# A change to a kernel

A Trainium2 kernel in raw Bass for eight cores. Each change is traced through the code before it is run; then its result is given, and at the end why.

## The inputs

From the reference program:

~~~python
kernel_name = 'mk_prb_d1_jaxref_1024_e9edbc'
def setup_inputs(seed: int = 0):
    np.random.seed(seed)
    _w = jnp.asarray
    def _L0_attn_setup():
        import jax, jax.numpy as jnp
        import numpy as np
        import math
        B, T, DIM = (4, 2048, 1024)
        N_HEADS, HEAD_DIM = (8, 128)
        WINDOW = 16
        EPS = 1e-06
        NEG = -1000000000.0
        def _alibi_slopes(n_heads):
            r = 2.0 ** (-8.0 / n_heads)
            return jnp.asarray([r ** i for i in range(n_heads)], dtype=jnp.float32)
        def _rms_norm(x, w, eps):
            var = jnp.mean(jnp.square(x), axis=-1, keepdims=True)
            return x * jax.lax.rsqrt(var + eps) * w
        key = jax.random.key(seed)
        ks = jax.random.split(key, 7)
        s = 1.0 / math.sqrt(DIM)
        return {'x': jax.random.normal(ks[0], (B, T, DIM), dtype=jnp.float32), 'wq': jax.random.normal(ks[1], (DIM, N_HEADS * HEAD_DIM), dtype=jnp.float32) * s, 'wk': jax.random.normal(ks[2], (DIM, N_HEADS * HEAD_DIM), dtype=jnp.float32) * s, 'wv': jax.random.normal(ks[3], (DIM, N_HEADS * HEAD_DIM), dtype=jnp.float32) * s, 'wo': jax.random.normal(ks[4], (N_HEADS * HEAD_DIM, DIM), dtype=jnp.float32) * s, 'q_norm_w': jnp.ones((N_HEADS * HEAD_DIM,), dtype=jnp.float32), 'k_norm_w': jnp.ones((N_HEADS * HEAD_DIM,), dtype=jnp.float32)}
    _L0_attn_in = _L0_attn_setup()
    def _L0_ffn_setup():
        import jax, jax.numpy as jnp
        import numpy as np
        B, S, H, F, E = (8, 2048, 1024, 4096, 8)
        INIT_LAMBDA = 0.2
        key = jax.random.key(seed)
        ks = jax.random.split(key, 12)
        std = 0.02
        return {'hidden_states': jax.random.normal(ks[0], (B, S, H), jnp.float32), 'gate_w1': jax.random.normal(ks[1], (H, H), jnp.float32) * 0.01, 'gate_b1': jnp.zeros((H,), jnp.float32), 'gate_w2': jax.random.normal(ks[2], (E, H), jnp.float32) * 0.01, 'gate_b2': jnp.full((E,), INIT_LAMBDA, jnp.float32), 'W1': jax.random.normal(ks[3], (F, H), jnp.float32) * std, 'b1': jax.random.normal(ks[4], (F,), jnp.float32) * std, 'W2': jax.random.normal(ks[5], (H, F), jnp.float32) * std, 'b2': jax.random.normal(ks[6], (H,), jnp.float32) * std, 'TW1': jax.random.normal(ks[7], (E, F, H), jnp.float32) * std, 'Tb1': jax.random.normal(ks[8], (E, F), jnp.float32) * std, 'TW2': jax.random.normal(ks[9], (E, H, F), jnp.float32) * std, 'Tb2': jax.random.normal(ks[10], (E, H), jnp.float32) * std}
    _L0_ffn_in = _L0_ffn_setup()
    _d = {
        "L0_attn_x": _L0_attn_in["x"],
        "L0_attn_wq": _L0_attn_in["wq"],
        "L0_attn_wk": _L0_attn_in["wk"],
        "L0_attn_wv": _L0_attn_in["wv"],
        "L0_attn_wo": _L0_attn_in["wo"],
        "L0_attn_q_norm_w": _L0_attn_in["q_norm_w"],
        "L0_attn_k_norm_w": _L0_attn_in["k_norm_w"],
        "L0_ffn_gate_w1": _L0_ffn_in["gate_w1"],
        "L0_ffn_gate_b1": _L0_ffn_in["gate_b1"],
        "L0_ffn_gate_w2": _L0_ffn_in["gate_w2"],
        "L0_ffn_gate_b2": _L0_ffn_in["gate_b2"],
        "L0_ffn_W1": _L0_ffn_in["W1"],
        "L0_ffn_b1": _L0_ffn_in["b1"],
        "L0_ffn_W2": _L0_ffn_in["W2"],
        "L0_ffn_b2": _L0_ffn_in["b2"],
        "L0_ffn_TW1": _L0_ffn_in["TW1"],
        "L0_ffn_Tb1": _L0_ffn_in["Tb1"],
        "L0_ffn_TW2": _L0_ffn_in["TW2"],
        "L0_ffn_Tb2": _L0_ffn_in["Tb2"],
    }
    _x0 = _d["L0_attn_x"]
    _d["L0_attn_x"] = jax.random.normal(jax.random.fold_in(jax.random.key(seed), 1), (4, 4096, 1024), dtype=_x0.dtype)
    del _x0
    return _d
~~~

## The kernel

This version passes the check below. Parts that the changes do not touch are left out, as marked.

~~~python
import math
import numpy as np
import ml_dtypes
from contextlib import ExitStack
import concourse.bass as bass
import concourse.mybir as mybir
from concourse.bass_utils import run_bass_kernel_spmd
F32 = mybir.dt.float32
BF16 = mybir.dt.bfloat16
AF = mybir.ActivationFunctionType
ALU = mybir.AluOpType
AX = mybir.AxisListType
BF = ml_dtypes.bfloat16
B, T, D = 4, 4096, 1024
OWN = 2048
NH, HD = 8, 128
FF = 4096
E = 8
NEG = -1e9
HALO = 16
XC = OWN + HALO
QB = 112
NB = 19
NU = 2 * NB
NX = 33
C_QW, C_KW, C_GB1, C_GW2, C_GB2, C_B1, C_TB1, C_B2, C_TB2, C_EPS = 0, 8, 16, 24, 88, 96, 128, 384, 392, 456
NCF = 460
B_ID, B_ONE, B_AL, B_AL0 = 0, 128, 256, 1280
NCB = 2304
S_ST, S_MV, S_LN, S_RS, S_HS, S_HB, S_PR, S_GR, S_G, S_MB1, S_MB2, S_NM, S_Z, S_RZ = (
    0, 72, 84, 90, 96, 160, 168, 232, 240, 248, 280, 288, 304, 320)
NSM = 336
def block_rows(b):
    return QB if b < NB - 1 else OWN - QB * (NB - 1)
def build_program():
    nc = bass.Bass("TRN2", target_bir_lowering=False, dynamic_dma_scratch_size=2048)
    def din(name, shape, dtype=F32):
        return nc.dram_tensor(name, list(shape), dtype, kind="ExternalInput").ap()
    x_d = din("x", (T, D))
    xh_d = din("xh", (HALO, D))
    xt_d = din("xt", (D, OWN))
    gw_d = din("gw", (8, 128, D))
    wq_d = din("wq", (8, 128, D))
    wk_d = din("wk", (8, 128, D))
    wv_d = din("wv", (2, 128, 4096))
    wo_d = din("wo", (8, 128, D))
    s1_d = din("s1", (16, 9, 128, 2048))
# ... lines 48 to 51 left out
    out_d = nc.dram_tensor("out", [D, OWN], F32, kind="ExternalOutput").ap()
    stack = ExitStack()
    def sb(name, cols, dtype=BF16):
        return stack.enter_context(nc.sbuf_tensor(name, [128, cols], dtype))[:]
    cf = sb("cf_s", NCF, F32)
    onesf = sb("onesf_s", 128, F32)
    cb = sb("cb_s", NCB)
    sm = sb("small", NSM, F32)
    XN = sb("xn", 8 * XC)
    A = [sb("baseA", 4096), sb("baseB", 4096)]
    R = [sb("ring0", 4096), sb("ring1", 4096), sb("ring2", 4096)]
    WQ = sb("wq_s", 8192)
    WK = sb("wk_s", 8192)
    WV = sb("wv_s", 8192)
    QY = sb("qy", 8 * OWN)
    KH = sb("kh", 8 * XC)
    GM = sb("gm", 10240)
    T1 = sb("tmp1", 4096)
    psb = [stack.enter_context(nc.psum_tensor("ps%d" % i, [128, 512], F32))[:] for i in range(8)]
    ps4 = [None, None]
    ident = cb[:, B_ID:B_ID + 128]
    ones = cb[:, B_ONE:B_ONE + 128]
    xn3 = XN.rearrange("p (k t) -> p k t", t=XC)
    qy3 = QY.rearrange("p (h t) -> p h t", t=OWN)
    kh3 = KH.rearrange("p (h t) -> p h t", t=XC)
# ... lines 77 to 85 left out
    OFF_RING = {3: 5, 4: 3, 5: 4, 6: 6, 7: 7, 8: 8, 12: 5, 13: 3, 14: 4, 15: 6, 19: 5, 20: 3, 21: 4,
                25: 9, 26: 10, 30: 9, 31: 10, 35: 9, 36: 10, 40: 9, 41: 10,
                48: 11, 49: 12, 53: 11, 54: 12, 58: 11, 59: 12, 63: 11, 67: 11, 71: 11, 75: 11}
    ON_RING = [n for n in range(128) if n not in OFF_RING]
    SLOT1 = [OFF_RING[n] if n in OFF_RING else (ON_RING.index(n) - len(ON_RING)) % 3 for n in range(128)]
    def before1(n):
        held = [k for k in range(n) if SLOT1[k] == SLOT1[n]]
        return held[-1] if held else None
    def turn1(n):
        return SLOT1[:n + 1].count(SLOT1[n])
    def block1(n):
        return slots1[SLOT1[n]]
# ... lines 98 to 112 left out
    FIVE = 80
    def slot2(n):
        return n % 4 if n < FIVE else (n - FIVE + 4) % 5
    SLOT2 = [slot2(n) for n in range(256)]
    def before2(n):
        held = [k for k in range(n) if SLOT2[k] == SLOT2[n]]
        return held[-1] if held else None
    def turn2(n):
        return SLOT2[:n + 1].count(SLOT2[n])
    wo = [WQ[:, 6144:7168], WQ[:, 7168:8192]]
    sq = [T1[:, i * 512:(i + 1) * 512] for i in range(2)]
    sqh = T1[:, 1024:1152]
    rl = T1[:, 1280:1312].bitcast(F32)
    rbh = T1[:, 1312:1344].bitcast(F32)
    rb = [T1[:, 1536:2560].bitcast(F32), T1[:, 2560:3584].bitcast(F32)]
    vt = [WQ[:, i * 512:(i + 1) * 512] for i in range(4)]
    pr = [WQ[:, 2048 + i * 512: 2048 + (i + 1) * 512] for i in range(4)]
    pt = [WQ[:, 4096 + i * 448: 4096 + (i + 1) * 448] for i in range(3)]
    names = (["d_x%d" % i for i in range(6)] + ["d_gw%d" % i for i in range(8)]
             + ["d_cf", "d_id", "d_cb", "d_wq", "d_wk", "d_wv", "d_base0", "d_base1"]
             + ["d_blk%d" % i for i in range(13)]
             + ["d_b20", "d_b21"] + ["d_s2%d" % i for i in range(5)]
             + ["d_xr%d" % i for i in range(4)] + ["d_st%d" % i for i in range(4)] + ["d_wo0", "d_wo1"]
             + ["v_st", "v_ag", "v_xn", "v_hb", "v_pr", "v_gr", "v_g", "v_mb", "v_merge", "v_kh", "v_khs",
                "v_scale", "v_max", "v_rz", "v_prob", "v_ptc", "v_out",
                "a_ln", "a_rs", "a_tr", "a_relu", "a_proj", "a_sq", "a_sqh", "a_lnh", "a_rbh", "a_ln1", "a_rb",
                "a_vt", "a_exp", "a_y", "a_gelu",
                "t_tr", "t_gate", "t_g", "t_proj", "t_kh", "t_ssqh", "t_ssq", "t_v", "t_s", "t_pt", "t_y",
                "t_f1", "t_f2", "t_fin"])
    S = {n: stack.enter_context(nc.semaphore(n)) for n in names}
    def c(i, n=1):
        return cf[:, i:i + n]
    def s(i, n=1):
        return sm[:, i:i + n]
    def gate_cols(ch):
        return xn3[:, :, HALO + 512 * ch: HALO + 512 * (ch + 1)] if ch < 4 else xo[ch % 2]
    def x_rows(i):
        return 128 if i < 32 else HALO
    LN_ORDER = list(range(16)) + [32] + list(range(16, 32))
    AFTER = {t: k for k, t in enumerate(LN_ORDER)}
    GW_FIRST = {8: 5}
    def load_block1(q, n):
        p, e = n // 8, n % 8
        if e == 0 and p >= 2:
            q.wait_ge(S["v_merge"], 8 * (p - 1))
            q.dma_start(out=base1[p % 2], in_=s1_d[p, 0]).then_inc(S["d_base%d" % (p % 2)], 16)
        if 3 <= n < 6:
            q.wait_ge(S["v_xn"], (30, 32, 33)[n - 3])
        if n in (25, 26):
            q.wait_ge(S["t_proj"], 32)
        if n in (48, 49):
            q.wait_ge(S["t_ssq"], 8)
        if n == 6:
            q.wait_ge(S["t_tr"], NX)
        if before1(n) is not None:
            q.wait_ge(S["v_merge"], before1(n) + 1)
        q.dma_start(out=block1(n), in_=s1_d[p, 1 + e]).then_inc(S["d_blk%d" % SLOT1[n]], 16)
    def sync_prog(q):
        q.dma_start(out=cb[:, 0:256], in_=cb_d[:, 0:256]).then_inc(S["d_id"], 16)
        for k, t in enumerate(LN_ORDER):
            if k == 1:
                q.dma_start(out=cf, in_=cf_d).then_inc(S["d_cf"], 16)
            if k in GW_FIRST:
                q.wait_ge(S["d_gw%d" % GW_FIRST[k]], 16)
            if k >= 6:
                q.wait_ge(S["v_xn"], k - 5)
            src = x_d[t * 128:(t + 1) * 128, :] if t < 32 else xh_d
            q.dma_start(out=xs[k % 6][0:x_rows(t), :], in_=src).then_inc(S["d_x%d" % (k % 6)], 16)
# ... lines 181 to 191 left out
        for g in range(32):
            if g < 2:
                q.wait_ge(S["v_merge"], 120)
            else:
                q.wait_ge(S["v_merge"], 128 + 8 * (g - 1))
            q.dma_start(out=base2[g % 2], in_=s2_d[g, 0]).then_inc(S["d_b2%d" % (g % 2)], 16)
            for e in range(8):
                n = 8 * g + e
                if n < 2:
                    q.wait_ge(S["v_merge"], 126)
                elif n < 4:
                    q.wait_ge(S["v_merge"], 128)
                elif n == FIVE:
                    q.wait_ge(S["t_f1"], 28)
                else:
                    q.wait_ge(S["v_merge"], 128 + before2(n) + 1)
                q.dma_start(out=ring2[SLOT2[n]], in_=s2_d[g, 1 + e]).then_inc(S["d_s2%d" % SLOT2[n]], 16)
    def gpsimd_prog(q):
        q.wait_ge(S["d_x2"], 16)
        for o in range(8):
            q.dma_start(out=gw[:, o * 1024:(o + 1) * 1024], in_=gw_d[o]).then_inc(S["d_gw%d" % o], 16)
        for h in range(8):
            q.wait_ge(S["v_xn"], 6 + h)
            q.dma_start(out=WQ[:, h * 1024:(h + 1) * 1024], in_=wq_d[h]).then_inc(S["d_wq"], 16)
        for h in range(8):
            q.wait_ge(S["v_xn"], 15 + h)
            q.dma_start(out=WK[:, h * 1024:(h + 1) * 1024], in_=wk_d[h]).then_inc(S["d_wk"], 16)
        for hf in range(2):
            for k in range(4):
                q.wait_ge(S["v_xn"], 25 + 4 * hf + k)
                q.dma_start(out=WV[:, hf * 4096 + k * 1024: hf * 4096 + (k + 1) * 1024],
                            in_=wv_d[hf][:, k * 1024:(k + 1) * 1024]).then_inc(S["d_wv"], 16)
        for ht in range(8):
            if ht < 2:
# ... lines 226 to 229 left out
    def merge1(v, n):
        p, e = n // 8, n % 8
        if e == 0:
            v.wait_ge(S["d_base%d" % (p % 2)], 16 * (p // 2 + 1))
        v.wait_ge(S["d_blk%d" % SLOT1[n]], 16 * turn1(n))
        if n == 0:
            v.wait_ge(S["v_g"], 1)
        else:
            v.wait_ge(S["v_merge"], n)
        dst = base1[p % 2]
        if e == 7:
            dst = m1[p]
            if p == 5:
                v.wait_ge(S["t_ssq"], 8)
            if p == 11:
                v.wait_ge(S["t_v"], NU)
            if p == 12:
                v.wait_ge(S["t_y"], NU)
        v.scalar_tensor_tensor(dst, block1(n), s(S_G + e), base1[p % 2],
                               op0=ALU.mult, op1=ALU.add).then_inc(S["v_merge"], 1)
    def merge2(v, n):
        g, e = n // 8, n % 8
        if e == 0:
            v.wait_ge(S["d_b2%d" % (g % 2)], 16 * (g // 2 + 1))
        v.wait_ge(S["d_s2%d" % SLOT2[n]], 16 * turn2(n))
        v.wait_ge(S["v_merge"], 128 + n)
        dst = base2[g % 2]
        if e == 7:
            dst = m2[g % NM2]
            if g in (4, 5):
                v.wait_ge(S["t_s"], NU)
            if g in (6, 7):
                v.wait_ge(S["t_f1"], 24)
            if g >= NM2:
                v.wait_ge(S["t_f2"], g - NM2 + 1)
        v.scalar_tensor_tensor(dst, ring2[SLOT2[n]], s(S_G + e), base2[g % 2],
                               op0=ALU.mult, op1=ALU.add).then_inc(S["v_merge"], 1)
    def ln_stats(v, k):
        t = LN_ORDER[k]
        rows, j = x_rows(t), k % 6
        v.wait_ge(S["d_x%d" % j], 16 * (k // 6 + 1))
        src = xs[j]
        for hf in range(2):
            v.bn_stats(sm[0:rows, S_ST + j * 12 + hf * 6: S_ST + j * 12 + (hf + 1) * 6],
                       src[0:rows, hf * 512:(hf + 1) * 512]).then_inc(S["v_st"], 1)
        v.wait_ge(S["v_st"], 2 * (k + 1))
        v.bn_aggr(sm[0:rows, S_MV + 2 * j: S_MV + 2 * j + 2],
                  sm[0:rows, S_ST + j * 12: S_ST + (j + 1) * 12]).then_inc(S["v_ag"], 1)
    def ln_norm(v, k):
        t = LN_ORDER[k]
        rows, j = x_rows(t), k % 6
        v.wait_ge(S["a_rs"], k + 1)
        if k >= 4:
            v.wait_ge(S["t_tr"], k - 3)
        v.tensor_scalar(xnb[k % 4][0:rows, :], xs[j][0:rows, :], sm[0:rows, S_MV + 2 * j: S_MV + 2 * j + 1],
                        sm[0:rows, S_RS + j: S_RS + j + 1],
                        op0=ALU.subtract, op1=ALU.mult).then_inc(S["v_xn"], 1)
    def scale_rows(v, r):
        is_k, ch = r // 4, r % 4
        v.wait_ge(S["a_rb"], r + 1)
        for hf in range(2):
            if is_k:
                dst = kh3[:, 4 * hf:4 * hf + 4, HALO + 512 * ch: HALO + 512 * (ch + 1)]
            else:
                dst = qy3[:, 4 * hf:4 * hf + 4, 512 * ch: 512 * (ch + 1)]
            v.tensor_tensor(dst, dst, rb[r % 2].unsqueeze(1).to_broadcast([128, 4, 512]),
                            op=ALU.mult).then_inc(S["v_scale"], 1)
    OUT_AFTER = (8, 11, 14, 17, 21, 25, 29, 31)
    def merge_biases(v):
        v.tensor_copy(s(S_MB1, 32), c(C_B1, 32)).then_inc(S["v_mb"], 1)
        v.tensor_copy(s(S_MB2, 8), c(C_B2, 8)).then_inc(S["v_mb"], 1)
        for e in range(E):
            v.wait_ge(S["v_mb"], 2 * e + 1)
            v.scalar_tensor_tensor(s(S_MB1, 32), c(C_TB1 + 32 * e, 32), s(S_G + e), s(S_MB1, 32),
                                   op0=ALU.mult, op1=ALU.add).then_inc(S["v_mb"], 1)
            v.wait_ge(S["v_mb"], 2 * e + 2)
            v.scalar_tensor_tensor(s(S_MB2, 8), c(C_TB2 + 8 * e, 8), s(S_G + e), s(S_MB2, 8),
                                   op0=ALU.mult, op1=ALU.add).then_inc(S["v_mb"], 1)
    def vector_prog(v):
        v.wait_ge(S["d_cf"], 16)
        ln_stats(v, 0)
        for k in range(NX):
            if k + 1 < NX:
                ln_stats(v, k + 1)
            ln_norm(v, k)
        v.wait_ge(S["a_relu"], 64)
        v.tensor_reduce(s(S_HB, 8), s(S_HS, 64).rearrange("p (o c) -> p o c", c=8), AX.X, ALU.add).then_inc(S["v_hb"], 1)
        v.wait_ge(S["v_hb"], 1)
        v.tensor_tensor(s(S_PR, 64).rearrange("p (o e) -> p o e", e=8), c(C_GW2, 64).rearrange("p (o e) -> p o e", e=8),
                        s(S_HB, 8).unsqueeze(2).to_broadcast([128, 8, 8]), op=ALU.mult).then_inc(S["v_pr"], 1)
        v.wait_ge(S["t_g"], 1)
        v.tensor_reduce(s(S_GR, 8), psb[6][:, 0:64].rearrange("p (o e) -> p e o", e=8), AX.X, ALU.add).then_inc(S["v_gr"], 1)
        v.wait_ge(S["v_gr"], 1)
        v.scalar_tensor_tensor(s(S_G, 8), s(S_GR, 8), 1.0 / T, c(C_GB2, 8),
                               op0=ALU.mult, op1=ALU.add).then_inc(S["v_g"], 1)
        n = 0
        for r in range(8):
            for _ in range((8, 6, 6, 5, 5, 4, 4, 5)[r]):
                merge1(v, n)
                n += 1
            scale_rows(v, r)
            if r == 4:
                v.wait_ge(S["v_merge"], 22)
                v.wait_ge(S["a_sqh"], 1)
                v.tensor_tensor(kh3[:, :, 0:HALO], psb[6][:, 0:128].rearrange("p (h t) -> p h t", t=HALO),
                                c(C_KW, 8).unsqueeze(2).to_broadcast([128, 8, HALO]),
                                op=ALU.mult).then_inc(S["v_kh"], 1)
                v.wait_ge(S["a_rbh"], 1)
                v.wait_ge(S["v_kh"], 1)
                v.tensor_tensor(kh3[:, :, 0:HALO], kh3[:, :, 0:HALO],
                                rbh.unsqueeze(1).to_broadcast([128, 8, HALO]), op=ALU.mult).then_inc(S["v_khs"], 1)
            if r == 5:
                merge_biases(v)
        for i in range(NU + 2):
            if i < NU:
                b = i // 2
                nq = block_rows(b)
                nk = nq + HALO
                v.wait_ge(S["t_s"], i + 1)
                if i >= 4:
                    v.wait_ge(S["a_exp"], 4 * (i - 3))
                v.tensor_reduce(sm[0:nq, S_NM + 4 * (i % 4): S_NM + 4 * (i % 4) + 4],
                                psb[2 + i % 2].rearrange("p (h t) -> p h t", t=128)[0:nq, :, 0:nk],
                                AX.X, ALU.max, negate=True).then_inc(S["v_max"], 1)
                merge1(v, n)
                n += 1
# ... lines 356 to 358 left out
                v.wait_ge(S["a_exp"], 4 * (i + 1))
                v.reciprocal(rz, z).then_inc(S["v_rz"], 1)
                v.wait_ge(S["v_rz"], i + 1)
                v.tensor_tensor(pv, pv, rz.unsqueeze(2).to_broadcast([nq, 4, nk]),
                                op=ALU.mult).then_inc(S["v_prob"], 1)
            if i >= 2:
                j = i - 2
# ... lines 366 to 387 left out
    def ln_rstd(a, k):
        t = LN_ORDER[k]
        rows, j = x_rows(t), k % 6
        a.wait_ge(S["v_ag"], k + 1)
        a.activation(sm[0:rows, S_LN + j: S_LN + j + 1], sm[0:rows, S_MV + 2 * j + 1: S_MV + 2 * j + 2], AF.Ln,
                     bias=cf[0:rows, C_EPS:C_EPS + 1]).then_inc(S["a_ln"], 1)
        a.wait_ge(S["a_ln"], k + 1)
        a.activation(sm[0:rows, S_RS + j: S_RS + j + 1], sm[0:rows, S_LN + j: S_LN + j + 1], AF.Exp,
                     scale=-0.5).then_inc(S["a_rs"], 1)
    def turn(a, k):
        t = LN_ORDER[k]
        a.wait_ge(S["t_tr"], k + 1)
        bank = psb[k % 2].bitcast(BF16)
        if t == 32:
            dst, src = xn3[:, :, 0:HALO], bank[:, 0:128].rearrange("p (k t) -> p k t", t=HALO)
        else:
            src = bank.rearrange("p (k t) -> p k t", t=128)
            dst = gate_cols(t // 4)[:, :, (t % 4) * 128:(t % 4 + 1) * 128]
            if t >= 24:
                a.wait_ge(S["t_gate"], 8 * (t // 4 - 1))
        a.activation(dst, src, AF.Copy).then_inc(S["a_tr"], 1)
    def scalar_prog(a):
        a.preload_act_table_set("natural_log_exp_and_others")
# ... lines 411 to 417 left out
        for ch in range(8):
            for o in range(8):
# ... lines 420 to 427 left out
                k = 8 * ch + o
                a.wait_ge(S["t_gate"], k + 1)
                bank = psb[2 + k % 4]
                a.activation(bank, bank, AF.Relu, bias=c(C_GB1 + o),
                             accum_out=s(S_HS + o * 8 + ch)).then_inc(S["a_relu"], 1)
        k = 0
        for r in range(8):
            is_k, ch = r // 4, r % 4
            if r == 4:
                a.wait_ge(S["v_merge"], 22)
            for h in range(8):
                a.wait_ge(S["t_proj"], k + 1)
                bank = psb[k % 4]
                if is_k:
                    dst = kh3[:, h, HALO + 512 * ch: HALO + 512 * (ch + 1)]
                else:
                    dst = qy3[:, h, 512 * ch: 512 * (ch + 1)]
                a.activation(sq[k % 2], bank, AF.Square, scale=1.0 / 32.0).then_inc(S["a_sq"], 1)
                a.activation(dst, bank, AF.Copy, scale=c((C_KW if is_k else C_QW) + h)).then_inc(S["a_proj"], 1)
                k += 1
                if k == 34:
                    a.wait_ge(S["t_kh"], 1)
                    a.activation(sqh, psb[6][:, 0:128], AF.Square, scale=1.0 / 32.0).then_inc(S["a_sqh"], 1)
                if k == 37:
                    a.wait_ge(S["t_ssqh"], 1)
                    a.activation(rl, psb[7][:, 0:HALO], AF.Ln, bias=c(C_EPS + 1)).then_inc(S["a_lnh"], 1)
                    a.wait_ge(S["a_lnh"], 1)
                    a.activation(rbh, rl, AF.Exp, scale=-0.5).then_inc(S["a_rbh"], 1)
            a.wait_ge(S["t_ssq"], r + 1)
            sums = psb[4 + r % 2]
            a.activation(sums, sums, AF.Ln, bias=c(C_EPS + 1)).then_inc(S["a_ln1"], 1)
            a.wait_ge(S["a_ln1"], r + 1)
            if r >= 2:
                a.wait_ge(S["v_scale"], 2 * (r - 1))
            if is_k:
                a.activation(rb[r % 2], sums, AF.Exp, scale=-0.5).then_inc(S["a_rb"], 1)
            else:
                a.activation(rb[r % 2], sums, AF.Exp, scale=-0.5, bias=c(C_EPS + 2)).then_inc(S["a_rb"], 1)
        a.wait_ge(S["v_merge"], 42)
        for i in range(NU + 3):
            if i < NU:
                nq = block_rows(i // 2)
                nk = nq + HALO
                a.wait_ge(S["v_max"], i + 1)
                if i >= 4:
                    a.wait_ge(S["t_pt"], i - 3)
                for j in range(4):
                    a.activation(pr[i % 4][0:nq, j * 128: j * 128 + nk], psb[2 + i % 2][0:nq, j * 128: j * 128 + nk],
                                 AF.Exp, bias=sm[0:nq, S_NM + 4 * (i % 4) + j: S_NM + 4 * (i % 4) + j + 1],
                                 accum_out=sm[0:nq, S_Z + 4 * (i % 4) + j: S_Z + 4 * (i % 4) + j + 1]
                                 ).then_inc(S["a_exp"], 1)
                a.wait_ge(S["t_v"], i + 1)
                a.activation(vt[i % 4][0:nk, :], psb[i % 2][0:nk, :], AF.Copy).then_inc(S["a_vt"], 1)
            if i >= 3:
                j = i - 3
                b, hf = j // 2, j % 2
                nq = block_rows(b)
                a.wait_ge(S["t_y"], j + 1)
                a.activation(qy3[:, 4 * hf:4 * hf + 4, QB * b: QB * b + nq],
                             psb[6 + j % 2][:, 0:448].rearrange("p (h t) -> p h t", t=QB)[:, :, 0:nq],
                             AF.Copy).then_inc(S["a_y"], 1)
        a.preload_act_table(AF.Gelu_apprx_tanh)
        a.wait_ge(S["v_mb"], 18)
        for f in range(24):
            a.wait_ge(S["t_f1"], f + 1)
# ... lines 493 to 497 left out
        for ch in range(4):
# ... lines 499 to 502 left out
        def load_x(ht, ch):
            a.dma_start(out=xr[ch], in_=xt_d[ht * 128:(ht + 1) * 128, ch * 512:(ch + 1) * 512]
                        ).then_inc(S["d_xr%d" % ch], 16)
        for ch in range(4):
# ... lines 507 to 516 left out
        for ch in range(4):
            a.wait_ge(S["d_st%d" % ch], 16 * 8)
    def turn_tile(t_, k):
        t = LN_ORDER[k]
        rows = x_rows(t)
        t_.wait_ge(S["v_xn"], k + 1)
        if k >= 2:
            t_.wait_ge(S["a_tr"], k - 1)
        bank = psb[k % 2].bitcast(BF16)
        for kt in range(8):
            mm = t_.transpose(bank[:, kt * rows:(kt + 1) * rows], xnb[k % 4][0:rows, kt * 128:(kt + 1) * 128],
                              ident[0:rows, 0:rows])
        mm.then_inc(S["t_tr"], 1)
    def f1_weights(f):
        return m1[f // 2][:, (f % 2) * 1024:(f % 2 + 1) * 1024]
    def attn_values(t_, i):
        b, hf = i // 2, i % 2
        nq = block_rows(b)
        nk = nq + HALO
        if i >= 2:
            t_.wait_ge(S["a_vt"], i - 1)
        else:
            t_.wait_ge(S["a_proj"], 61 + i)
        for kt in range(8):
            mm = t_.matmul(psb[i % 2][0:nk, :], xn3[:, kt, QB * b: QB * b + nk],
                           WV[:, hf * 4096 + kt * 512: hf * 4096 + (kt + 1) * 512], start=(kt == 0), stop=(kt == 7))
        mm.then_inc(S["t_v"], 1)
        if i >= 2:
            t_.wait_ge(S["a_exp"], 4 * (i - 1))
        else:
            t_.wait_ge(S["a_proj"], 63 + i)
        t_.wait_ge(S["v_scale"], 8 + 2 * ((QB * b + nq - 1) // 512 + 1))
        al = (B_AL0 if b == 0 else B_AL) + hf * 512
        pS = psb[2 + i % 2]
        t_.matmul(pS[0:nq, :], ident[0:nq, 0:nq], cb[0:nq, al:al + 512], start=True, stop=False)
        for j in range(4):
            h = 4 * hf + j
            mm = t_.matmul(pS[0:nq, j * 128: j * 128 + nk], qy3[:, h, QB * b: QB * b + nq],
                           kh3[:, h, QB * b: QB * b + nk], start=False, stop=(j == 3))
        mm.then_inc(S["t_s"], 1)
    def attn_turn(t_, i):
        nq = block_rows(i // 2)
        nk = nq + HALO
        t_.wait_ge(S["v_prob"], i + 1)
        if i >= 2:
            t_.wait_ge(S["v_ptc"], i - 1)
        else:
            t_.wait_ge(S["a_rb"], 7 + i)
        bank = psb[4 + i % 2].bitcast(BF16)
        for j in range(4):
            mm = t_.transpose(bank[0:nk, j * QB: j * QB + nq], pr[i % 4][0:nq, j * 128: j * 128 + nk],
                              ident[0:nq, 0:nq])
        mm.then_inc(S["t_pt"], 1)
    def attn_apply(t_, i):
        nq = block_rows(i // 2)
        nk = nq + HALO
        t_.wait_ge(S["v_ptc"], i + 1)
        t_.wait_ge(S["a_vt"], i + 1)
        if i >= 2:
            t_.wait_ge(S["a_y"], i - 1)
        bank = psb[6 + i % 2]
        for j in range(4):
            mm = t_.matmul(bank[:, j * QB: j * QB + nq], vt[i % 4][0:nk, j * 128:(j + 1) * 128],
                           pt[i % 3][0:nk, j * QB: j * QB + nq], start=True, stop=True)
        mm.then_inc(S["t_y"], 1)
    def tensor_prog(t_):
        t_.wait_ge(S["d_id"], 16)
# ... lines 584 to 586 left out
        for ch in range(8):
            for o in range(8):
# ... lines 589 to 591 left out
                if o == 0:
                    t_.wait_ge(S["a_tr"], 4 * (ch + 1) + (ch >= 4))
                if k >= 4:
                    t_.wait_ge(S["a_relu"], k - 3)
                cols = gate_cols(ch)
                for kt in range(8):
                    mm = t_.matmul(psb[2 + k % 4], gw[:, o * 1024 + kt * 128: o * 1024 + (kt + 1) * 128],
                                   cols[:, kt, :], start=(kt == 0), stop=(kt == 7))
                mm.then_inc(S["t_gate"], 1)
                if o % 2 == 0:
                    for _ in range(2 if ch == 3 and o == 0 else 1):
                        if nt < NX:
                            turn_tile(t_, nt)
                            nt += 1
        t_.wait_ge(S["v_pr"], 1)
        t_.wait_ge(S["d_cf"], 32)
        t_.matmul(psb[6][:, 0:64], onesf, s(S_PR, 64), start=True, stop=True).then_inc(S["t_g"], 1)
        t_.wait_ge(S["a_tr"], NX)
        t_.wait_ge(S["a_relu"], 64)
        t_.wait_ge(S["d_wq"], 128)
        k = 0
        for r in range(8):
            is_k, ch = r // 4, r % 4
            wt = WK if is_k else WQ
            for h in range(8 + 1):
                if h < 8:
                    if k == 32:
                        t_.wait_ge(S["d_wk"], 128)
                    if k >= 4:
                        t_.wait_ge(S["a_proj"], k - 3)
                    for kt in range(8):
                        mm = t_.matmul(psb[k % 4], wt[:, h * 1024 + kt * 128: h * 1024 + (kt + 1) * 128],
                                       xn3[:, kt, HALO + 512 * ch: HALO + 512 * (ch + 1)],
                                       start=(kt == 0), stop=(kt == 7))
                    mm.then_inc(S["t_proj"], 1)
                    k += 1
                if h >= 1:
                    j = 8 * r + h - 1
                    t_.wait_ge(S["a_sq"], j + 1)
                    if h == 1 and r >= 2:
                        t_.wait_ge(S["a_rb"], r - 1)
                    mm = t_.matmul(psb[4 + r % 2], ones, sq[j % 2], start=(h == 1), stop=(h == 8))
                if k == 33 and h == 0:
                    t_.wait_ge(S["v_gr"], 1)
                    for hh in range(8):
                        for kt in range(8):
                            mm = t_.matmul(psb[6][:, hh * HALO:(hh + 1) * HALO],
                                           WK[:, hh * 1024 + kt * 128: hh * 1024 + (kt + 1) * 128],
                                           xn3[:, kt, 0:HALO], start=(kt == 0), stop=(kt == 7))
                    mm.then_inc(S["t_kh"], 1)
                if k == 36 and h == 3:
                    t_.wait_ge(S["a_sqh"], 1)
                    for hh in range(8):
                        mh = t_.matmul(psb[7][:, 0:HALO], ones, sqh[:, hh * HALO:(hh + 1) * HALO],
                                       start=(hh == 0), stop=(hh == 7))
                    mh.then_inc(S["t_ssqh"], 1)
            mm.then_inc(S["t_ssq"], 1)
        t_.wait_ge(S["d_wv"], 128)
        t_.wait_ge(S["d_cb"], 16)
        t_.wait_ge(S["v_khs"], 1)
        t_.wait_ge(S["a_rb"], 7)
        for i in range(NU + 3):
            if i < NU:
                attn_values(t_, i)
            if 2 <= i < NU + 2:
                attn_turn(t_, i - 2)
            if i >= 3:
                attn_apply(t_, i - 3)
        t_.wait_ge(S["v_ptc"], NU)
        t_.wait_ge(S["a_y"], NU)
        for f in range(24):
            t_.wait_ge(S["v_merge"], 8 * (f // 2 + 1))
            if f >= 2:
                t_.wait_ge(S["a_gelu"], 4 * (f - 1))
            w = f1_weights(f)
            for kt in range(8):
                for ch in range(4):
                    mm = t_.matmul(psb[4 * (f % 2) + ch], w[:, kt * 128:(kt + 1) * 128],
                                   xn3[:, kt, HALO + 512 * ch: HALO + 512 * (ch + 1)],
                                   start=(kt == 0), stop=(kt == 7))
            mm.then_inc(S["t_f1"], 1)
        for ch in range(4):
            for f in range(24, 32):
                j = f - 24
                if ch == 0:
                    t_.wait_ge(S["v_merge"], 8 * (f // 2 + 1))
                    t_.wait_ge(S["a_gelu"], 92 if j < 4 else 96)
                    if j < 4:
                        t_.wait_ge(S["a_gelu"], 92)
# ... lines 681 to 728 left out
_NC_CACHE = {}
def _mask(first):
    q = np.arange(QB)[:, None]
    k = np.arange(128)[None, :]
    rel = k - HALO - q
    bad = (rel > 0) | (rel < -16)
    if first:
        bad = bad | (k < HALO)
    m = np.zeros((128, NH * 128), dtype=np.float32)
    for h in range(NH):
        m[0:QB, h * 128:(h + 1) * 128] = np.where(bad, NEG, (0.5 ** h) * rel)
    return m
def kernel(**inputs):
# ... lines 742 to 744 left out
    def f(k):
        return np.asarray(inputs[k], dtype=np.float32)
    def tiles(w, n):
        kk, mm = w.shape
        w = w.reshape(kk // 128, 128, n, mm // n)
        return np.ascontiguousarray(w.transpose(2, 1, 0, 3)).reshape(n, 128, (kk // 128) * (mm // n))
    def cols(v_):
        return v_.reshape(-1, 128).T
# ... lines 753 to 775 left out
    cfv[:, C_EPS + 2] = -0.5 * math.log(HD)
    shared = {
        "gw": tiles(f("L0_ffn_gate_w1").T, 8),
        "wq": tiles(f("L0_attn_wq"), 8), "wk": tiles(f("L0_attn_wk"), 8),
        "wv": tiles(f("L0_attn_wv"), 2), "wo": tiles(f("L0_attn_wo"), 8),
        "s1": s1, "s2": s2, "cf": cfv, "onesf": np.ones((128, 128), dtype=np.float32),
    }
    in_maps = []
    for core in range(8):
# ... lines 785 to 800 left out
    for core in range(8):
# ... lines 802 to 805 left out
~~~

## The check

Each version is built for the chip and then run in the instruction-level simulator with its race detector on. The run must end, and the outputs must be finite and agree with the reference within bounds. A version can fail by a data race, a semaphore race, a deadlock, NaN or inf, wrong values, a read of memory that it has not written, or a refusal by the build. The simulator fills memory that was never written with NaN and refuses most reads of bytes that still belong to an earlier tile. The race detector takes semaphore waits and drains, with what follows from them, as order. Queue order serves between TensorE's matmuls and transposes, except in the row-tile case below; on another engine it does not order a compute instruction's write after an earlier compute instruction's read, whatever the distance. It also counts as data races, when nothing orders them, two engines on one PSUM bank and 32-partition quadrant, reads included; two matmuls from different row tiles of one tiling mode into one bank and quadrant; and two Pool instructions in which different Q7 cores both read or both write the same 16 partitions, the cores being counted from each operand's start partition. A wait on an engine's compute instruction covers its earlier compute instructions. Most reads of SBUF or PSUM bytes last written under another tensor's name are refused, padding included.

## Change 1, to the kernel above

~~~diff
--- before.py
+++ after.py
@@ -30,6 +30,7 @@
 S_ST, S_MV, S_LN, S_RS, S_HS, S_HB, S_PR, S_GR, S_G, S_MB1, S_MB2, S_NM, S_Z, S_RZ = (
     0, 72, 84, 90, 96, 160, 168, 232, 240, 248, 280, 288, 304, 320)
 NSM = 336
+S_CW, S_SS, S_SL, S_SR = S_ST, S_ST + 8, S_ST + 12, S_ST + 16
 def block_rows(b):
     return QB if b < NB - 1 else OWN - QB * (NB - 1)
 def build_program():
@@ -40,8 +41,8 @@
     xh_d = din("xh", (HALO, D))
     xt_d = din("xt", (D, OWN))
     gw_d = din("gw", (8, 128, D))
-    wq_d = din("wq", (8, 128, D))
-    wk_d = din("wk", (8, 128, D))
+    wq_d = din("wq", (2, 128, 4096))
+    wk_d = din("wk", (2, 128, 4096))
     wv_d = din("wv", (2, 128, 4096))
     wo_d = din("wo", (8, 128, D))
     s1_d = din("s1", (16, 9, 128, 2048))
@@ -67,8 +68,8 @@
     KH = sb("kh", 8 * XC)
     GM = sb("gm", 10240)
     T1 = sb("tmp1", 4096)
-    psb = [stack.enter_context(nc.psum_tensor("ps%d" % i, [128, 512], F32))[:] for i in range(8)]
-    ps4 = [None, None]
+    PS = stack.enter_context(nc.psum_tensor("ps", [128, 4096], F32))[:]
+    psb = [PS[:, 512 * i: 512 * (i + 1)] for i in range(8)]
     ident = cb[:, B_ID:B_ID + 128]
     ones = cb[:, B_ONE:B_ONE + 128]
     xn3 = XN.rearrange("p (k t) -> p k t", t=XC)
@@ -120,11 +121,24 @@
     def turn2(n):
         return SLOT2[:n + 1].count(SLOT2[n])
     wo = [WQ[:, 6144:7168], WQ[:, 7168:8192]]
-    sq = [T1[:, i * 512:(i + 1) * 512] for i in range(2)]
-    sqh = T1[:, 1024:1152]
-    rl = T1[:, 1280:1312].bitcast(F32)
-    rbh = T1[:, 1312:1344].bitcast(F32)
-    rb = [T1[:, 1536:2560].bitcast(F32), T1[:, 2560:3584].bitcast(F32)]
+    sqj = T1[:, 0:1024]
+    qn = [T1[:, 1024:2048], T1[:, 2048:3072]]
+    NT = 33
+    def tile_rows(i):
+        return HALO if i == 16 else 128
+    def tile_cols(i):
+        if i == 16:
+            return slice(0, HALO)
+        tt = i if i < 16 else i - 17
+        return slice(HALO + 128 * tt, HALO + 128 * (tt + 1))
+    def tile_psum(i):
+        return PS[0:tile_rows(i), 1024 * (i % 2): 1024 * (i % 2) + 1024]
+    def turned(i, h0, nh):
+        rows = tile_rows(i)
+        bank = psb[(6 if i >= 16 and h0 >= 4 else 4) + i % 2].bitcast(BF16)
+        return bank[:, 0:8 * rows].rearrange("p (h t) -> p h t", t=rows)[:, h0:h0 + nh, :]
+    def small_col(i, at):
+        return sm[0:tile_rows(i), at + i % 4: at + i % 4 + 1]
     vt = [WQ[:, i * 512:(i + 1) * 512] for i in range(4)]
     pr = [WQ[:, 2048 + i * 512: 2048 + (i + 1) * 512] for i in range(4)]
     pt = [WQ[:, 4096 + i * 448: 4096 + (i + 1) * 448] for i in range(3)]
@@ -133,11 +147,11 @@
              + ["d_blk%d" % i for i in range(13)]
              + ["d_b20", "d_b21"] + ["d_s2%d" % i for i in range(5)]
              + ["d_xr%d" % i for i in range(4)] + ["d_st%d" % i for i in range(4)] + ["d_wo0", "d_wo1"]
-             + ["v_st", "v_ag", "v_xn", "v_hb", "v_pr", "v_gr", "v_g", "v_mb", "v_merge", "v_kh", "v_khs",
-                "v_scale", "v_max", "v_rz", "v_prob", "v_ptc", "v_out",
-                "a_ln", "a_rs", "a_tr", "a_relu", "a_proj", "a_sq", "a_sqh", "a_lnh", "a_rbh", "a_ln1", "a_rb",
+             + ["v_st", "v_ag", "v_xn", "v_hb", "v_pr", "v_gr", "v_g", "v_mb", "v_merge", "v_cw", "v_kt",
+                "v_max", "v_rz", "v_prob", "v_ptc", "v_out",
+                "a_ln", "a_rs", "a_tr", "a_relu", "a_sq", "a_ln1", "a_rb", "a_qn", "a_ev",
                 "a_vt", "a_exp", "a_y", "a_gelu",
-                "t_tr", "t_gate", "t_g", "t_proj", "t_kh", "t_ssqh", "t_ssq", "t_v", "t_s", "t_pt", "t_y",
+                "t_tr", "t_gate", "t_g", "t_proj", "t_tq", "t_v", "t_s", "t_pt", "t_y",
                 "t_f1", "t_f2", "t_fin"])
     S = {n: stack.enter_context(nc.semaphore(n)) for n in names}
     def c(i, n=1):
@@ -159,9 +173,9 @@
         if 3 <= n < 6:
             q.wait_ge(S["v_xn"], (30, 32, 33)[n - 3])
         if n in (25, 26):
-            q.wait_ge(S["t_proj"], 32)
+            q.wait_ge(S["t_proj"], 16)
         if n in (48, 49):
-            q.wait_ge(S["t_ssq"], 8)
+            q.wait_ge(S["t_tq"], NT)
         if n == 6:
             q.wait_ge(S["t_tr"], NX)
         if before1(n) is not None:
@@ -212,10 +226,10 @@
             q.dma_start(out=gw[:, o * 1024:(o + 1) * 1024], in_=gw_d[o]).then_inc(S["d_gw%d" % o], 16)
         for h in range(8):
             q.wait_ge(S["v_xn"], 6 + h)
-            q.dma_start(out=WQ[:, h * 1024:(h + 1) * 1024], in_=wq_d[h]).then_inc(S["d_wq"], 16)
+            q.dma_start(out=WQ[:, h * 1024:(h + 1) * 1024], in_=wq_d[h // 4][:, (h % 4) * 1024:(h % 4 + 1) * 1024]).then_inc(S["d_wq"], 16)
         for h in range(8):
             q.wait_ge(S["v_xn"], 15 + h)
-            q.dma_start(out=WK[:, h * 1024:(h + 1) * 1024], in_=wk_d[h]).then_inc(S["d_wk"], 16)
+            q.dma_start(out=WK[:, h * 1024:(h + 1) * 1024], in_=wk_d[h // 4][:, (h % 4) * 1024:(h % 4 + 1) * 1024]).then_inc(S["d_wk"], 16)
         for hf in range(2):
             for k in range(4):
                 q.wait_ge(S["v_xn"], 25 + 4 * hf + k)
@@ -240,7 +254,7 @@
         if e == 7:
             dst = m1[p]
             if p == 5:
-                v.wait_ge(S["t_ssq"], 8)
+                v.wait_ge(S["t_proj"], NT)
             if p == 11:
                 v.wait_ge(S["t_v"], NU)
             if p == 12:
@@ -284,16 +298,11 @@
         v.tensor_scalar(xnb[k % 4][0:rows, :], xs[j][0:rows, :], sm[0:rows, S_MV + 2 * j: S_MV + 2 * j + 1],
                         sm[0:rows, S_RS + j: S_RS + j + 1],
                         op0=ALU.subtract, op1=ALU.mult).then_inc(S["v_xn"], 1)
-    def scale_rows(v, r):
-        is_k, ch = r // 4, r % 4
-        v.wait_ge(S["a_rb"], r + 1)
-        for hf in range(2):
-            if is_k:
-                dst = kh3[:, 4 * hf:4 * hf + 4, HALO + 512 * ch: HALO + 512 * (ch + 1)]
-            else:
-                dst = qy3[:, 4 * hf:4 * hf + 4, 512 * ch: 512 * (ch + 1)]
-            v.tensor_tensor(dst, dst, rb[r % 2].unsqueeze(1).to_broadcast([128, 4, 512]),
-                            op=ALU.mult).then_inc(S["v_scale"], 1)
+    def k_high(v, i):
+        v.wait_ge(S["t_tq"], i + 1)
+        v.tensor_tensor(kh3[:, 4:8, tile_cols(i)], turned(i, 4, 4),
+                        s(S_CW + 4, 4).unsqueeze(2).to_broadcast([128, 4, tile_rows(i)]),
+                        op=ALU.mult).then_inc(S["v_kt"], 1)
     OUT_AFTER = (8, 11, 14, 17, 21, 25, 29, 31)
     def merge_biases(v):
         v.tensor_copy(s(S_MB1, 32), c(C_B1, 32)).then_inc(S["v_mb"], 1)
@@ -322,23 +331,19 @@
         v.wait_ge(S["v_gr"], 1)
         v.scalar_tensor_tensor(s(S_G, 8), s(S_GR, 8), 1.0 / T, c(C_GB2, 8),
                                op0=ALU.mult, op1=ALU.add).then_inc(S["v_g"], 1)
+        v.tensor_tensor(s(S_CW, 8), c(C_QW, 8), c(C_KW, 8), op=ALU.mult).then_inc(S["v_cw"], 1)
         n = 0
-        for r in range(8):
-            for _ in range((8, 6, 6, 5, 5, 4, 4, 5)[r]):
+        for _ in range(25):
+            merge1(v, n)
+            n += 1
+        v.wait_ge(S["v_cw"], 1)
+        v.wait_ge(S["v_merge"], 22)
+        for i in range(16, NT):
+            k_high(v, i)
+            for _ in range(2 if i % 3 == 1 else 1):
                 merge1(v, n)
                 n += 1
-            scale_rows(v, r)
-            if r == 4:
-                v.wait_ge(S["v_merge"], 22)
-                v.wait_ge(S["a_sqh"], 1)
-                v.tensor_tensor(kh3[:, :, 0:HALO], psb[6][:, 0:128].rearrange("p (h t) -> p h t", t=HALO),
-                                c(C_KW, 8).unsqueeze(2).to_broadcast([128, 8, HALO]),
-                                op=ALU.mult).then_inc(S["v_kh"], 1)
-                v.wait_ge(S["a_rbh"], 1)
-                v.wait_ge(S["v_kh"], 1)
-                v.tensor_tensor(kh3[:, :, 0:HALO], kh3[:, :, 0:HALO],
-                                rbh.unsqueeze(1).to_broadcast([128, 8, HALO]), op=ALU.mult).then_inc(S["v_khs"], 1)
-            if r == 5:
+            if i == 18:
                 merge_biases(v)
         for i in range(NU + 2):
             if i < NU:
@@ -430,39 +435,37 @@
                 bank = psb[2 + k % 4]
                 a.activation(bank, bank, AF.Relu, bias=c(C_GB1 + o),
                              accum_out=s(S_HS + o * 8 + ch)).then_inc(S["a_relu"], 1)
-        k = 0
-        for r in range(8):
-            is_k, ch = r // 4, r % 4
-            if r == 4:
-                a.wait_ge(S["v_merge"], 22)
-            for h in range(8):
-                a.wait_ge(S["t_proj"], k + 1)
-                bank = psb[k % 4]
-                if is_k:
-                    dst = kh3[:, h, HALO + 512 * ch: HALO + 512 * (ch + 1)]
+        a.wait_ge(S["v_cw"], 1)
+        for i in range(NT + 1):
+            if i < NT:
+                a.wait_ge(S["t_proj"], i + 1)
+                a.activation(sqj[0:tile_rows(i), :], tile_psum(i), AF.Square, scale=1.0 / 32.0,
+                             accum_out=small_col(i, S_SS)).then_inc(S["a_sq"], 1)
+                a.wait_ge(S["a_sq"], i + 1)
+                a.activation(small_col(i, S_SL), small_col(i, S_SS), AF.Ln,
+                             bias=cf[0:tile_rows(i), C_EPS + 1:C_EPS + 2]).then_inc(S["a_ln1"], 1)
+                a.wait_ge(S["a_ln1"], i + 1)
+                if i < 16:
+                    a.activation(small_col(i, S_SR), small_col(i, S_SL), AF.Exp, scale=-0.5,
+                                 bias=cf[0:tile_rows(i), C_EPS + 2:C_EPS + 3]).then_inc(S["a_rb"], 1)
                 else:
-                    dst = qy3[:, h, 512 * ch: 512 * (ch + 1)]
-                a.activation(sq[k % 2], bank, AF.Square, scale=1.0 / 32.0).then_inc(S["a_sq"], 1)
-                a.activation(dst, bank, AF.Copy, scale=c((C_KW if is_k else C_QW) + h)).then_inc(S["a_proj"], 1)
-                k += 1
-                if k == 34:
-                    a.wait_ge(S["t_kh"], 1)
-                    a.activation(sqh, psb[6][:, 0:128], AF.Square, scale=1.0 / 32.0).then_inc(S["a_sqh"], 1)
-                if k == 37:
-                    a.wait_ge(S["t_ssqh"], 1)
-                    a.activation(rl, psb[7][:, 0:HALO], AF.Ln, bias=c(C_EPS + 1)).then_inc(S["a_lnh"], 1)
-                    a.wait_ge(S["a_lnh"], 1)
-                    a.activation(rbh, rl, AF.Exp, scale=-0.5).then_inc(S["a_rbh"], 1)
-            a.wait_ge(S["t_ssq"], r + 1)
-            sums = psb[4 + r % 2]
-            a.activation(sums, sums, AF.Ln, bias=c(C_EPS + 1)).then_inc(S["a_ln1"], 1)
-            a.wait_ge(S["a_ln1"], r + 1)
-            if r >= 2:
-                a.wait_ge(S["v_scale"], 2 * (r - 1))
-            if is_k:
-                a.activation(rb[r % 2], sums, AF.Exp, scale=-0.5).then_inc(S["a_rb"], 1)
-            else:
-                a.activation(rb[r % 2], sums, AF.Exp, scale=-0.5, bias=c(C_EPS + 2)).then_inc(S["a_rb"], 1)
+                    a.activation(small_col(i, S_SR), small_col(i, S_SL), AF.Exp, scale=-0.5).then_inc(S["a_rb"], 1)
+                a.wait_ge(S["a_rb"], i + 1)
+                if i >= 2:
+                    a.wait_ge(S["t_tq"], i - 1)
+                a.activation(qn[i % 2][0:tile_rows(i), :], tile_psum(i), AF.Copy,
+                             scale=small_col(i, S_SR)).then_inc(S["a_qn"], 1)
+            if i >= 1:
+                j = i - 1
+                a.wait_ge(S["t_tq"], j + 1)
+                if j < 16:
+                    a.activation(qy3[:, :, 128 * j:128 * (j + 1)], turned(j, 0, 8), AF.Copy).then_inc(S["a_ev"], 1)
+                else:
+                    if j == 16:
+                        a.wait_ge(S["v_merge"], 22)
+                    for h in range(4):
+                        act = a.activation(kh3[:, h, tile_cols(j)], turned(j, h, 1)[:, 0, :], AF.Copy, scale=s(S_CW + h))
+                    act.then_inc(S["a_ev"], 1)
         a.wait_ge(S["v_merge"], 42)
         for i in range(NU + 3):
             if i < NU:
@@ -536,7 +539,7 @@
         if i >= 2:
             t_.wait_ge(S["a_vt"], i - 1)
         else:
-            t_.wait_ge(S["a_proj"], 61 + i)
+            t_.wait_ge(S["a_qn"], NT)
         for kt in range(8):
             mm = t_.matmul(psb[i % 2][0:nk, :], xn3[:, kt, QB * b: QB * b + nk],
                            WV[:, hf * 4096 + kt * 512: hf * 4096 + (kt + 1) * 512], start=(kt == 0), stop=(kt == 7))
@@ -544,8 +547,10 @@
         if i >= 2:
             t_.wait_ge(S["a_exp"], 4 * (i - 1))
         else:
-            t_.wait_ge(S["a_proj"], 63 + i)
-        t_.wait_ge(S["v_scale"], 8 + 2 * ((QB * b + nq - 1) // 512 + 1))
+            t_.wait_ge(S["a_qn"], NT)
+        last = (QB * b + nq - 1) // 128
+        t_.wait_ge(S["a_ev"], 18 + last)
+        t_.wait_ge(S["v_kt"], 2 + last)
         al = (B_AL0 if b == 0 else B_AL) + hf * 512
         pS = psb[2 + i % 2]
         t_.matmul(pS[0:nq, :], ident[0:nq, 0:nq], cb[0:nq, al:al + 512], start=True, stop=False)
@@ -561,7 +566,8 @@
         if i >= 2:
             t_.wait_ge(S["v_ptc"], i - 1)
         else:
-            t_.wait_ge(S["a_rb"], 7 + i)
+            t_.wait_ge(S["a_ev"], NT)
+            t_.wait_ge(S["v_kt"], 17)
         bank = psb[4 + i % 2].bitcast(BF16)
         for j in range(4):
             mm = t_.transpose(bank[0:nk, j * QB: j * QB + nq], pr[i % 4][0:nq, j * 128: j * 128 + nk],
@@ -609,47 +615,34 @@
         t_.wait_ge(S["a_tr"], NX)
         t_.wait_ge(S["a_relu"], 64)
         t_.wait_ge(S["d_wq"], 128)
-        k = 0
-        for r in range(8):
-            is_k, ch = r // 4, r % 4
-            wt = WK if is_k else WQ
-            for h in range(8 + 1):
-                if h < 8:
-                    if k == 32:
-                        t_.wait_ge(S["d_wk"], 128)
-                    if k >= 4:
-                        t_.wait_ge(S["a_proj"], k - 3)
-                    for kt in range(8):
-                        mm = t_.matmul(psb[k % 4], wt[:, h * 1024 + kt * 128: h * 1024 + (kt + 1) * 128],
-                                       xn3[:, kt, HALO + 512 * ch: HALO + 512 * (ch + 1)],
+        for i in range(NT + 1):
+            if i < NT:
+                wt = WQ if i < 16 else WK
+                rows = tile_rows(i)
+                if i == 16:
+                    t_.wait_ge(S["d_wk"], 128)
+                if i >= 2:
+                    t_.wait_ge(S["a_qn"], i - 1)
+                for kt in range(8):
+                    for hf in range(2):
+                        mm = t_.matmul(psb[2 * (i % 2) + hf][0:rows, :], xn3[:, kt, tile_cols(i)],
+                                       wt[:, hf * 4096 + kt * 512: hf * 4096 + (kt + 1) * 512],
                                        start=(kt == 0), stop=(kt == 7))
-                    mm.then_inc(S["t_proj"], 1)
-                    k += 1
-                if h >= 1:
-                    j = 8 * r + h - 1
-                    t_.wait_ge(S["a_sq"], j + 1)
-                    if h == 1 and r >= 2:
-                        t_.wait_ge(S["a_rb"], r - 1)
-                    mm = t_.matmul(psb[4 + r % 2], ones, sq[j % 2], start=(h == 1), stop=(h == 8))
-                if k == 33 and h == 0:
-                    t_.wait_ge(S["v_gr"], 1)
-                    for hh in range(8):
-                        for kt in range(8):
-                            mm = t_.matmul(psb[6][:, hh * HALO:(hh + 1) * HALO],
-                                           WK[:, hh * 1024 + kt * 128: hh * 1024 + (kt + 1) * 128],
-                                           xn3[:, kt, 0:HALO], start=(kt == 0), stop=(kt == 7))
-                    mm.then_inc(S["t_kh"], 1)
-                if k == 36 and h == 3:
-                    t_.wait_ge(S["a_sqh"], 1)
-                    for hh in range(8):
-                        mh = t_.matmul(psb[7][:, 0:HALO], ones, sqh[:, hh * HALO:(hh + 1) * HALO],
-                                       start=(hh == 0), stop=(hh == 7))
-                    mh.then_inc(S["t_ssqh"], 1)
-            mm.then_inc(S["t_ssq"], 1)
+                mm.then_inc(S["t_proj"], 1)
+            if i >= 1:
+                j = i - 1
+                rows = tile_rows(j)
+                t_.wait_ge(S["a_qn"], j + 1)
+                if j >= 2:
+                    t_.wait_ge(S["a_ev"], j - 1)
+                if j >= 18:
+                    t_.wait_ge(S["v_kt"], j - 17)
+                for h in range(8):
+                    mm = t_.transpose(turned(j, h, 1)[:, 0, :], qn[j % 2][0:rows, h * 128:(h + 1) * 128],
+                                      ident[0:rows, 0:rows])
+                mm.then_inc(S["t_tq"], 1)
         t_.wait_ge(S["d_wv"], 128)
         t_.wait_ge(S["d_cb"], 16)
-        t_.wait_ge(S["v_khs"], 1)
-        t_.wait_ge(S["a_rb"], 7)
         for i in range(NU + 3):
             if i < NU:
                 attn_values(t_, i)
@@ -776,7 +769,7 @@
     cfv[:, C_EPS + 2] = -0.5 * math.log(HD)
     shared = {
         "gw": tiles(f("L0_ffn_gate_w1").T, 8),
-        "wq": tiles(f("L0_attn_wq"), 8), "wk": tiles(f("L0_attn_wk"), 8),
+        "wq": tiles(f("L0_attn_wq"), 2), "wk": tiles(f("L0_attn_wk"), 2),
         "wv": tiles(f("L0_attn_wv"), 2), "wo": tiles(f("L0_attn_wo"), 8),
         "s1": s1, "s2": s2, "cf": cfv, "onesf": np.ones((128, 128), dtype=np.float32),
     }
~~~

### Trace

1. The diff, hunk by hunk.
 - Constants: `S_CW`, `S_SS`, `S_SL`, `S_SR` at columns 0, 8, 12, 16 of `sm`, inside `S_ST`.
 - `wq`/`wk` become (2,128,4096); the gpsimd loads and the host `tiles(...,2)` follow.
 - PSUM becomes one tensor `PS` with `psb` as slices; `ps4` goes.
 - T1: `sqj` 0:1024 and `qn` 1024:3072 replace `sq`, `sqh`, `rl`, `rbh`, `rb`.
 - Semaphores: `v_kh`, `v_khs`, `v_scale`, `a_proj`, `t_kh`, `t_ssq` and others go; `v_cw`, `v_kt`, `a_qn`, `a_ev`, `t_tq` come.
 - Block loads 25/26 wait `t_proj` 16, loads 48/49 wait `t_tq` 33, `m1[5]` waits `t_proj` 33.
 - Vector: `k_high` and a new merge schedule. Scalar: per-token-tile norm. Tensor: 33 token tiles, then transposes. Attention waits are recounted.

2. Weights. `tiles(w,2)` gives [hf, p, kt, 512] flattened. Eighth h of WQ comes from `wq_d[h // 4][:, (h % 4) * 1024:...]`, so WQ holds hf*4096 + kt*512 + c. The matmul reads `wt[:, hf * 4096 + kt * 512: ...]`, which matches. Stationary is `xn3[:, kt, tile_cols(i)]` with M = 128 (16 for i=16), N = 512, and output is one bank. Interleaving hf uses two different banks, so each `start` clears only its own. Eight loads of 16 still give `d_wq` 128 and `d_wk` 128.

3. Are the `S_ST` columns free when reused? `ln_norm` waits `a_rs` k+1, and scalar issued that after `v_ag` k+1, so vector has every `bn_aggr` ordered before the `v_cw` write. Scalar waits `S["v_cw"]` 1 before any write at 8..19. Vector waits `v_cw` 1 before `k_high`. All columns sit under the name "small", and each is written before it is read.

4. Scalar trip i, by hand. Square reads `PS[rows, 1024*(i%2): +1024]`, two banks; the Trainium skill (Advanced Engine Details) says trn2 can read several PSUM banks in one instruction. The accumulator goes to column 8+i%4, and Ln waits `a_sq`, Exp waits `a_ln1`, Copy waits `a_rb`.
 - Rewrites four trips on: SS and SL are covered by `a_ln1` and `a_rb`.
 - SR is read by Copy i, on which scalar has no direct wait. At trip i+1 scalar waits `t_tq` i+1, and tensor issued that after `a_qn` i+1. Closed.
 - `sqj` is rewritten after the `a_sq` wait. `qn[i%2]` is rewritten after `t_tq` i-1, the transposes of tile i-2. Closed.
 - Scale 1/32 squared sums to the mean over 1024. Q also gets the -0.5 ln(128) bias; K does not.

5. Tensor trip i. Banks 2*(i%2) and the next are rewritten after `a_qn` i-1, meaning tile i-2, whose Square precedes its Copy.
 - Trip 0: banks 0..3 follow `a_tr` 33 and `a_relu` 64.
 - Transposes of j wait `a_qn` j+1, `a_ev` j-1 (tile j-2), and for j>=18 `v_kt` j-17, which is tile j-2 since tile 16 is count 1. At j=32, `v_kt` 15 is tile 30. Right.
 - Outputs are bf16 in and out; 8*128 bf16 is 2048 bytes, one bank. At j=16 each is [128,16].
 - All operands start at partition 0, so no second row tile appears.

6. Bank 6 lost `t_.wait_ge(S["v_gr"], 1)`. Can the tile 16 transposes into bank 6 meet the `v_gr` reduce? Vector waits `v_gr` 1 before `v_g`, then issues `v_cw`; scalar waits `v_cw`; tensor waits `a_qn`. The chain orders them.

7. Do scalar and vector meet in one bank? For K tiles, `turned` puts heads 0-3 in bank 4+i%2 (scalar) and heads 4-7 in 6+i%2 (vector). For Q tiles only scalar reads, in 4+i%2. Tensor fills the other parity meanwhile. No shared bank.

8. `k_high`: one PSUM input (bf16) and one broadcast SBUF input, output SBUF; legal for VectorE. It writes `kh3[:, 4:8, tile_cols(i)]`; scalar writes heads 0..3 with per-partition scale `s(S_CW + h)`. The q and k norm weights are folded as a product into K, which leaves each dot product unchanged. Both writers wait `v_merge` 22, as the old K writes did; the off-ring loads reusing slots 3..5 end at block 21.

9. Merge counts. 25 come first, then i=16..32 gives 17 plus one extra at 16, 19, 22, 25, 28, 31: 23, total 48 (before: 43).
 - Block 25 is loaded after `t_proj` 16, the last Q tile, so WQ is unread by then. None of the first 25 merges needs it.
 - Does merge 47 block? It is the one at i=32, after `t_tq` 33, so `t_proj` 33 is already met.
 - Block 48 waits `t_tq` 33, and its merge comes at attention trip 0. That `t_tq` needs only `v_kt` 15 and merges up to about 45, all from earlier loads. No cycle.
 - The attention loop's printed merges take n to 86, below 95 where `t_v` 38 is waited for. The later merge loop is in omitted lines of vector_prog, as is part of gpsimd_prog's `wo` waits; neither can be judged.

10. Do 25 merges without the interleaved `scale_rows` waits lose an order? `m1[0..2]` are written at 7, 15, 23. By then vector has `a_relu` 64 and `t_g`, so every gate matmul is complete. Old merge 7 also ran before any `scale_rows`. The addresses are in omitted lines, but readers before projection are covered. Closed as far as printed.

11. Start-up deadlock at the Q/K boundary.
 - Tensor trip 16 gives `t_proj` 17 and `t_tq` 16.
 - Scalar trip 16 gives `a_qn` 17 (needs `t_tq` 15) and `a_ev` 16.
 - Tensor trip 17 matmul needs `a_qn` 16; its transposes j=16 need `a_qn` 17 and `a_ev` 15.
 - Scalar trip 17 needs `t_tq` 16, then 17, then `v_merge` 22, which vector reaches without any `t_tq`.
 - Last trip 33: tensor j=32 needs `a_qn` 33 and `a_ev` 31; scalar j=32 then gives `a_ev` 33.
 Everything proceeds.

12. Attention. For block b, the last token tile is `last`; its K tile is 17+last, hence `a_ev` 18+last and `v_kt` 2+last. With last=15 these are 33 and 17, the totals. Those counts include the halo and all Q tiles. Banks 0..3 wait `a_qn` 33; banks 4, 5 wait `a_ev` 33 and `v_kt` 17 in `attn_turn`, which precedes `attn_apply` into 6, 7. WQ's `vt`/`pr` writes still wait `v_merge` 42, and the last block on slots 9/10 is 41.

13. T1 or WK under slots 11/12: `t_tq` 33 implies every `qn` read, every Square and every WK matmul. `m1[5]` on `t_proj` 33 covers WK. Uses of T1 stay inside its old 0:3584.

14. Forecast. Nothing printed fails. The riskiest access is the bank 6 transpose of tile 16 after the removed wait, closed by `a.wait_ge(S["v_cw"], 1)` through `a_qn`. The remaining doubt is in omitted lines: the merge tail, and any wait on a removed or recounted semaphore. A pass is expected.

Verdict before the run: it passes the check (chance of passing: 86 in 100).

### Result

The version passed the check.

## Why change 1 passed

A near version failed with a data race:

~~~text
PsumBankConflict: PSUM bank conflict (core 0): Activation READ(ps) and the earlier DVE READ(ps) both use PSUM bank 4, partitions 0-31, and nothing orders them: the earlier instruction is DVE instruction #163 and engine Activation is only synchronized with DVE instructions through #159.
Prior Instruction I-6749 : DVE TensorTensor out=[dt.bfloat16@kh_set+8256:[[16512, 128], [2064, 4], [1, 16]]] in=[dt.bfloat16@ps_set+4160:[[8192, 128], [1, 64]], dt.float32@small_set+4:[[336, 128], [1, 4], [0, 16]]] op=AluOpType.mult  update:S[v_kt]++1
[cut]
~~~

From that version to this one:

~~~diff
--- before.py
+++ after.py
@@ -134,7 +134,8 @@
     def tile_psum(i):
         return PS[0:tile_rows(i), 1024 * (i % 2): 1024 * (i % 2) + 1024]
-    def turned(i):
+    def turned(i, h0, nh):
         rows = tile_rows(i)
-        return psb[4 + i % 2].bitcast(BF16)[:, 0:8 * rows].rearrange("p (h t) -> p h t", t=rows)
+        bank = psb[(6 if i >= 16 and h0 >= 4 else 4) + i % 2].bitcast(BF16)
+        return bank[:, 0:8 * rows].rearrange("p (h t) -> p h t", t=rows)[:, h0:h0 + nh, :]
     def small_col(i, at):
         return sm[0:tile_rows(i), at + i % 4: at + i % 4 + 1]
@@ -300,5 +301,5 @@
     def k_high(v, i):
         v.wait_ge(S["t_tq"], i + 1)
-        v.tensor_tensor(kh3[:, 4:8, tile_cols(i)], turned(i)[:, 4:8, :],
+        v.tensor_tensor(kh3[:, 4:8, tile_cols(i)], turned(i, 4, 4),
                         s(S_CW + 4, 4).unsqueeze(2).to_broadcast([128, 4, tile_rows(i)]),
                         op=ALU.mult).then_inc(S["v_kt"], 1)
@@ -459,10 +460,10 @@
                 a.wait_ge(S["t_tq"], j + 1)
                 if j < 16:
-                    a.activation(qy3[:, :, 128 * j:128 * (j + 1)], turned(j), AF.Copy).then_inc(S["a_ev"], 1)
+                    a.activation(qy3[:, :, 128 * j:128 * (j + 1)], turned(j, 0, 8), AF.Copy).then_inc(S["a_ev"], 1)
                 else:
                     if j == 16:
                         a.wait_ge(S["v_merge"], 22)
                     for h in range(4):
-                        act = a.activation(kh3[:, h, tile_cols(j)], turned(j)[:, h, :], AF.Copy, scale=s(S_CW + h))
+                        act = a.activation(kh3[:, h, tile_cols(j)], turned(j, h, 1)[:, 0, :], AF.Copy, scale=s(S_CW + h))
                     act.then_inc(S["a_ev"], 1)
         a.wait_ge(S["v_merge"], 42)
@@ -638,5 +639,5 @@
                     t_.wait_ge(S["v_kt"], j - 17)
                 for h in range(8):
-                    mm = t_.transpose(turned(j)[:, h, :], qn[j % 2][0:rows, h * 128:(h + 1) * 128],
+                    mm = t_.transpose(turned(j, h, 1)[:, 0, :], qn[j % 2][0:rows, h * 128:(h + 1) * 128],
                                       ident[0:rows, 0:rows])
                 mm.then_inc(S["t_tq"], 1)
~~~

The easiest place to break is the K eviction, where two engines empty one transposed tile at once: ScalarE copies heads 0 to 3 and VectorE's `k_high` scales heads 4 to 7, both released by the same `t_tq` count, with no wait between them.

The deciding rule is in the check and in the Trainium skill's PSUM page: two engines on one bank and quadrant conflict, reads included, even on disjoint columns. The page reports the error on silicon for ScalarE and VectorE reads together.

The line that keeps it right is `bank = psb[(6 if i >= 16 and h0 >= 4 else 4) + i % 2].bitcast(BF16)`: K heads 4 to 7 go to bank 6 or 7, the rest to 4 or 5. Writer and readers share this function, so they agree.

The near version returned `psb[4 + i % 2]` for all heads. Its message shows that: the DVE input at `ps_set+4160` is bank 4 (bf16 4096) plus 64, which is head 4 of the 16-row tile 16, written to `kh_set+8256`, head 4. The Activation instruction is cut; it is likely a head copy of the same tile. It was synchronized with DVE only through #159, likely by the `v_merge` wait, while the read was #163.

Reuse stays ordered by `a_ev` `j - 1` and `v_kt` `j - 17`.

The trace in hindsight. The forecast was right. Step 7 decided it: it asked whether ScalarE and VectorE meet in one bank and answered with the split of K heads between 4+i%2 and 6+i%2. Step 5 supports it with the `v_kt` count. Step 14 ranked the bank 6 transpose above this access, though both are closed.

One number is only approximate. Step 9: "merges up to about 45"; `k_high` for tile 30 follows 25 + 14 + 5 = 44 merges. The conclusion stands.

Left-out lines: step 9 leaves the merge tail and the `wo` waits unjudged, and the addresses in steps 10 and 13 are not printed. The pass settles those doubts for the simulator; nothing was shown on a chip.

To carry over. When a change lets ScalarE and VectorE evict parts of one PSUM tile without a wait between them, compute the bank and quadrants each reads for every tile: disjoint columns of one bank and quadrant still conflict, even when both only read.
